# A change to a kernel

A Trainium2 kernel in raw Bass. Each change is traced through the code before it is run; then its result is given, and at the end why.

## The inputs

From the reference program:

~~~python
kernel_name = 'mk_perceiver_d2_seqx_r4_b472a0'
~~~

The reference program's inputs, by name, type and shape:

~~~text
x: float32 [1, 128, 256]
ctx_512: float32 [1, 12544, 128]
L0_xattn_Wq: float32 [256, 256]
L0_xattn_bq: float32 [256]
L0_xattn_Wk: float32 [128, 256]
L0_xattn_bk: float32 [256]
L0_xattn_Wv: float32 [128, 256]
L0_xattn_bv: float32 [256]
L0_xattn_Wo: float32 [256, 256]
L0_xattn_bo: float32 [256]
L0_attn_Wq: float32 [256, 1024]
L0_attn_Wk: float32 [256, 1024]
L0_attn_Wv: float32 [256, 1024]
L0_attn_Wo: float32 [1024, 256]
L0_attn_bo: float32 [256]
L0_ffn_ln_gamma: float32 [256]
L0_ffn_ln_beta: float32 [256]
L0_ffn_gate_w: float32 [8, 256]
L0_ffn_w1: float32 [8, 512, 256]
L0_ffn_w2: float32 [8, 256, 512]
L1_xattn_Wq: float32 [256, 256]
L1_xattn_Wkv: float32 [512, 128]
L1_xattn_Wo: float32 [256, 256]
L1_attn_Wq: float32 [256, 256]
L1_attn_Wk: float32 [256, 256]
L1_attn_Wv: float32 [256, 256]
L1_attn_Wu: float32 [256, 256]
L1_attn_Wo: float32 [256, 256]
L1_ffn_Wg: float32 [16, 256]
L1_ffn_We_gate: float32 [16, 128, 256]
L1_ffn_We_up: float32 [16, 128, 256]
L1_ffn_We_down: float32 [16, 256, 128]
L1_ffn_Ws_gate: float32 [512, 256]
L1_ffn_Ws_up: float32 [512, 256]
L1_ffn_Ws_down: float32 [256, 512]
L1_ffn_Wsg: float32 [1, 256]
~~~

## The kernel

This version passes the check below. Parts that the changes do not touch are left out, as marked.

~~~python
from contextlib import ExitStack
import concourse.bass as bass
import numpy as np
from concourse import mybir
F32 = mybir.dt.float32
BF16 = mybir.dt.bfloat16
ALU = mybir.AluOpType
ACT = mybir.ActivationFunctionType
AX = mybir.AxisListType
P = 128
D = 256
DC = D // P
CD = 128
KEYS = 12544
HEADS = 16
HD = D // HEADS
VW = HD + 1
TILES = KEYS // P
CHUNK = 1792
CHUNKS = KEYS // CHUNK
CT = CHUNK // P
UNIT = 448
UNITS = KEYS // UNIT
UPC = CHUNK // UNIT
GT = 7
GROUPS = TILES // GT
FIRST = CHUNKS + 1
GPC = CT // GT
GH = 8
BATCHES = 4
REST_SLOTS = 2
PREP = (("K", 0, 1), ("K", 1, 3), ("K", 2, 5), ("K", 3, 7), ("V", 0, 9), ("V", 1, 10), ("V", 2, 11), ("V", 3, 13))
FIRST_PREP = (("K", 0), ("K", 1), ("V", 0), ("K", 2), ("V", 1), ("K", 3), ("V", 2), ("V", 3))
V_TILES = ((0, 3), (3, 6), (6, 10), (10, 14))
V_BEFORE_MAX = 3
HALF_READ = 3
K_AT = {j: n for kind, n, j in PREP if kind == "K"}
V_AT = {j: n for kind, n, j in PREP if kind == "V"}
MAX_AHEAD = 6
EARLY = -(-MAX_AHEAD // UPC)
STACK = 6 * HD
QPART = (0, 0, 0, 1, 1, 2)
KROWS = ((0, 3), (48, 2), (80, 1))
SROWS = STACK + 3
LH, LD = 16, 64
LEPS = 1e-3
E0, F0 = 8, 512
E1, F1 = 16, 128
FS = 512
SLOTS1 = E1 + FS // F1
EPP = SLOTS1 // (GH // 2)
LN_EPS = 1e-5
_CONSTS = {"ident": P, "causal": P, "numsel": 2 * P - HD, "densel": 2 * P - HD, "blockdiag": P,
           "rev0": E0, "rev1": E1, "onecol": 31, "spread": LH * LD}
def _const_at(name):
    at = 0
    for n, w in _CONSTS.items():
        if n == name:
            return at, at + w
        at += w
# ... lines 61 to 63 left out
    def put(name, a):
        lo, hi = _const_at(name)
        out[:, lo:hi] = a
# ... lines 67 to 78 left out
def program(nc, a, out):
    ctx = ExitStack()
    with ctx:
        def sb(name, shape, dt=F32):
            return ctx.enter_context(nc.sbuf_tensor(name, shape, dt))
        sems = {}
        def sem(name):
            if name not in sems:
                sems[name] = ctx.enter_context(nc.semaphore(name))
            return sems[name]
        k_scratch = nc.dram_tensor("k_scratch", [2, HEADS, 3, HD, KEYS], BF16, kind="Internal").ap()
        v_scratch = nc.dram_tensor("v_scratch", [2 * HEADS, P, TILES * VW], F32, kind="Internal").ap()
        q_scratch = nc.dram_tensor("q_scratch", [2, 3, D, P], BF16, kind="Internal").ap()
        consts = sb("consts", [P, sum(_CONSTS.values())])
        def const(name):
            lo, hi = _const_at(name)
            return consts[:, lo:hi]
        ident, causal, blockdiag = const("ident"), const("causal"), const("blockdiag")
        numsel, densel, onecol, spread = const("numsel"), const("densel"), const("onecol"), const("spread")
# ... lines 98 to 113 left out
        attnT = sb("attnT", [P, DC, P])
        rden = sb("rden", [P, DC, P])
# ... lines 116 to 133 left out
        w2 = region_w[:, 0:32 * D].rearrange("p (f c) -> p f c", f=32)
# ... lines 135 to 137 left out
        o_heads = sb("o_heads", [P, HEADS, P])
        PARTS = CHUNK * 3 // 2
        VRING = GH * CT * VW
# ... lines 141 to 152 left out
        link = sb("link", [P, 8, P])
        linv = o_heads[:, 0:8, :].rearrange("p a b -> p (a b)")
        lin_oT = o_heads[:, 8:16, :]
        lin_aT = vbuf[:, :, :].rearrange("p a b -> p (a b)")[:, 0:LH * P].rearrange("p (h n) -> p h n", h=LH)
        lin_rd = probs[0:LH, 0, 0:P]
        w_kvu = sb("w_kvu", [P, DC, 3 * D])
        w_q2 = region_w[:, 15360:15872].rearrange("p (k n) -> p k n", k=DC)
        w_o2 = region_w[:, 15872:16384].rearrange("p (k n) -> p k n", k=DC)
        q2T = linq[:, 0:2, :]
        kvu = o_heads[:, 0:6, :].rearrange("p a b -> p (a b)")
        kvm = linq[:, 2:4, :]
        o2 = linq[:, 4:6, :].rearrange("p a b -> p (a b)")
        o2sq = linq[:, 6:8, :].rearrange("p a b -> p (a b)")
        o2T = link[:, 0:2, :]
        h1T = vbuf[:, :, :].rearrange("p a b -> p (a b)")[:, 0:20 * P].rearrange("p (e n) -> p e n", e=20)
        acc = link[:, 0:8, :].rearrange("p a b -> p (a b)").rearrange("p (s c) -> p s c", s=4)
        silu_g = probs[:, :, 0:4 * P]
        psum = ctx.enter_context(nc.psum_tensor("psum", [P, 8, 512], F32))
        bank = [psum[:, b, :] for b in range(8)]
        s_slots = [psum[:, 0:2, :].rearrange("p a b -> p (a b)"), psum[:, 2:4, :].rearrange("p a b -> p (a b)")]
        o_bank = bank[4]
        x_bank = bank[5]
        a_banks = [bank[6], bank[7]]
        block = ctx.enter_context(nc.Block())
        KREST_AHEAD, VBATCH_AHEAD = 2, BATCHES
        REDUCED_AHEAD = 2
        SPLIT_AHEAD = REST_SLOTS
        STORED_K, STORED_V = 16 * GH, 16
        def prep_use(p, c):
            return FIRST // 2 + CHUNKS * p + c - FIRST
        def halves(eng, layer, pair):
            for half in range(2):
                p = (2 * layer + half + 1) % 4
                some = lambda c: c if p else None
                first = half * (GH // 2)
                with eng.Fori(first, first + GH // 2 - 1) as i:
                    c = 2 * (i - first) + p % 2
                    pair(i, False, p, (some(c), some(c + 1)))
                pair(first + GH // 2 - 1, half == 1, p, (None if p % 2 else some(CHUNKS - 1), None))
        def batch_tiles(m):
            return range(*V_TILES[m])
        def once(eng, name, *pairs):
            for dst, src in pairs:
                eng.dma_start(dst, src).then_inc(sem(name), 16)
            return 16 * len(pairs)
        on_all = lambda v: v.rearrange("(a n) -> a n", a=1).broadcast_to([P, v.shape[0]])
        def vcols(buf, t):
            return vbuf[:, buf, t * VW:t * VW + 32]
        def stack(eng, layer, h, buf, cols, name):
            for row, parts in KROWS:
                rows = parts * HD
                eng.dma_start(kstack[row:row + rows, buf, cols],
                              k_scratch[layer, bass.ds(h, 1)].rearrange("a s d k -> (a s d) k")[0:rows, cols])\
                    .then_inc(sem(name), 16)
        @block.sync
        def _(sp):
# ... lines 209 to 211 left out
            def load_ctx(c, buf, half):
                at = half * (CHUNK // 2)
                sp.dma_start(ctx_buf[buf][:, at:at + CHUNK // 2],
                             a["ctxT"][:, bass.ds(c * CHUNK + at, CHUNK // 2)])\
                    .then_inc(sem(f"ctx_loaded{buf}_{half}"), 16)
            def store_k(p, c, g, buf):
                sp.wait_ge(sem("k_unit_split"), SPLIT_AHEAD + UPC * (g + 1))
                for h in range(GH):
                    sp.dma_start(k_scratch[p // 2, GH * (p % 2) + h, :, :, bass.ds(c * CHUNK, CHUNK)]
                                 .rearrange("s d k -> d s k"), k_parts[buf][h * HD:(h + 1) * HD])\
                        .then_inc(sem(f"k_stored{buf}"), 16)
            def store_v(p, c, g, buf):
                sp.wait_ge(sem("v_batch_done"), VBATCH_AHEAD + BATCHES * (g + 1))
                sp.dma_start(v_scratch[GH * p:GH * (p + 1), :, bass.ds(c * CT * VW, CT * VW)]
                             .rearrange("h p n -> p h n"),
                             v_ring[buf].rearrange("p h t c -> p h (t c)")).then_inc(sem(f"v_stored{buf}"), 16)
# ... lines 228 to 235 left out
            def stack_q(layer):
                sp.wait_ge(sem("q_split"), layer + 1)
                for g in range(DC):
                    sp.dma_start(q_scratch[layer, :, g * P:(g + 1) * P, :].rearrange("s r n -> r s n"), qp[:, g])\
                        .then_inc(sem("q_stored"), 16)
                sp.wait_ge(sem("q_stored"), 16 * DC * (layer + 1))
                for b, s in enumerate(QPART):
                    sp.dma_start(qstack[b * HD:(b + 1) * HD, :, :],
                                 q_scratch[layer, s].rearrange("(h d) n -> d h n", d=HD))\
                        .then_inc(sem("q_stacked"), 16)
            def after_chunk(p, c, g, buf, ahead=None):
                if ahead is not None:
                    sp.wait_ge(sem("v_in_psum"), BATCHES * (g + 1))
                    for half in range(2):
                        load_ctx(c + ahead, buf, half)
                store_k(p, c, g, buf)
                store_v(p, c, g, buf)
# ... lines 253 to 259 left out
            def load_k(layer, h, buf, c):
                stack(sp, layer, h, buf, slice(c * CHUNK, (c + 1) * CHUNK), f"k_loaded{buf}_{c}")
            def load_v(layer, h, buf):
                sp.dma_start(vbuf[:, buf, 0:TILES * VW],
                             v_scratch[bass.ds(layer * HEADS + h, 1)].rearrange("a p n -> p (a n)"))\
                    .then_inc(sem(f"v_loaded{buf}"), 16)
            def load_ones(buf):
                sp.dma_start(kstack[STACK:SROWS, buf, :], a["ones"]).then_inc(sem(f"ones_loaded{buf}"), 16)
            def second_stack_start(layer):
                for c in range(EARLY):
                    load_k(layer, 1, 1, c)
            after_chunk(0, CHUNKS - 1, CHUNKS - 1, 0, 2)
            sp.wait_ge(sem("v_in_psum"), BATCHES * FIRST)
            second_stack_start(0)
            for buf, uses in ((0, FIRST // 2), (1, FIRST // 2 - 1)):
# ... lines 275 to 279 left out
            def attention_loads(layer):
# ... lines 281 to 286 left out
                else:
                    store_v(3, 0, 3 * CHUNKS, 0)
                    store_k(3, 0, 3 * CHUNKS, 0)
                    sp.wait_ge(sem("k_in_psum"), UPC * (3 * CHUNKS + 1))
                    sp.wait_ge(sem("v_in_psum"), BATCHES * (3 * CHUNKS + 1))
                    for half in range(2):
                        load_ctx(1, 0, half)
# ... lines 294 to 304 left out
                def head(h, par, more, p, c, new_piece, extra=None):
                    g = CHUNKS * (p or 0) + c if p else None
                    for cc in range(CHUNKS):
                        if more:
                            sp.wait_ge(sem("scores_done"), (base + h) * GROUPS + GPC * (cc + 1))
                            if new_piece:
                                sp.wait_ge(sem("k_stored0"), STORED_K * (prep_use(new_piece, cc) + 2))
# ... lines 312 to 314 left out
                        if p and cc == 5 and not (isinstance(c, int) and c == CHUNKS - 1):
                            sp.wait_ge(sem("v_in_psum"), BATCHES * g + HALF_READ)
                            load_ctx(c + 1, 0, 0)
                        if extra and cc == 5:
                            extra()
                    if p:
                        if not (isinstance(c, int) and c == CHUNKS - 1):
                            sp.wait_ge(sem("v_in_psum"), BATCHES * (g + 1))
                            load_ctx(c + 1, 0, 1)
                        store_v(p, c, g, 0)
                    if more:
                        sp.wait_ge(sem("head_done"), base + h + 1)
                        if new_piece:
                            sp.wait_ge(sem("v_stored0"), STORED_V * (prep_use(new_piece, CHUNKS) + 1))
                        load_v(layer, h + 2, par)
                for half in range(2):
# ... lines 331 to 334 left out
                        def lin_in():
                            cols = bass.ds(n * (3072 // 4), 3072 // 4)
                            once(sp, "lin_weights_loaded",
                                 (lin_w[:, :, cols], a["lin_w"].rearrange("(k p) n -> p k n", p=P)[:, :, cols]))
                        def lin_out():
                            once(sp, "lin_weights_loaded",
                                 (lin_wo[:, bass.ds(2 * n, 2), :],
                                  a["lin_wo"].rearrange("(f p) c -> p f c", p=P)[:, bass.ds(2 * n, 2), :]))
                        def experts_in():
                            cols = bass.ds(n * EPP * P, EPP * P)
                            for s in range(2):
                                once(sp, "experts_loaded",
                                     (we_in[:, :, s, cols], a["we_in"][:, s, cols].rearrange("(k p) f -> p k f", p=P)))
                        def experts_out():
                            once(sp, "experts_loaded",
                                 (we_out[:, bass.ds(n * EPP, EPP), :],
                                  a["we_out"].rearrange("(e p) c -> p e c", p=P)[:, bass.ds(n * EPP, EPP), :]))
# ... lines 352 to 362 left out
                    beside = weights(i)
                    new_piece = p if half == 0 else None
                    head(2 * i, 0, half == 0, None if p % 2 else p, CHUNKS - 1, new_piece, beside[0])
                    if layer == 0 and half == 1:
                        sp.wait_ge(sem("k_stored0"), STORED_K * (prep_use(2, CHUNKS) + 1))
                        sp.wait_ge(sem("v_stored0"), STORED_V * (prep_use(2, CHUNKS) + 1))
                        once(sp, "w1_loaded", (w1[:, :, :], a["w1"].rearrange("(k p) n -> p k n", p=P)))
                    head(2 * i + 1, 1, half == 0, None, 0, new_piece, beside[1])
                    if layer == 1 and half == 0:
                        for part in range(2):
                            sp.wait_ge(sem(f"ctx_loaded0_{part}"), 16 * (prep_use(3, CHUNKS) + 1))
                        once(sp, "lin2_weights_loaded",
                             (w_q2, a["w_q2"].rearrange("(k p) n -> p k n", p=P)),
                             (w_o2, a["w_o2"].rearrange("(k p) n -> p k n", p=P)))
            attention_loads(0)
            sp.wait_ge(sem("head_done"), HEADS)
            load_ones(0)
            for c in range(CHUNKS):
                load_k(1, 0, 0, c)
            second_stack_start(1)
            w2_rows = a["w2"].rearrange("(f p) c -> p f c", p=P)
            sp.wait_ge(sem("lin_v_in_psum"), 2)
            once(sp, "w2_loaded", (w2[:, 0:24, :], w2_rows[:, 0:24, :]))
            sp.wait_ge(sem("block_out"), 2)
            once(sp, "w2_loaded", (w2[:, 24:32, :], w2_rows[:, 24:32, :]))
            for h in range(2):
                load_v(1, h, h)
            sp.wait_ge(sem("h0_in_psum"), E0)
            for half in range(2):
                load_ctx(0, 0, half)
            sp.wait_ge(sem("expert_in_psum"), E0)
            load_ones(1)
            stack_q(1)
            attention_loads(1)
            sp.wait_ge(sem("out_ready"), 1)
            sp.dma_start(out, xs[:, 6, :]).then_inc(sem("out_stored"), 16)
            sp.wait_ge(sem("out_stored"), 16)
        @block.tensor
        def _(pe):
            mm, tr = pe.matmul, pe.transpose
            def transpose_xhat(k, src, slot, b):
                for c in range(DC):
                    ins = tr(bank[b][:, c * P:(c + 1) * P], src[:, c * P:(c + 1) * P], ident)
                ins.then_inc(sem("xhatT_in_psum"), 1)
            def project_q(layer, par, b):
                for g in range(DC):
                    for c in range(DC):
                        ins = mm(bank[b][:, g * P:(g + 1) * P], wq[:, layer, c, g * P:(g + 1) * P],
                                 xhatT[:, par, c, :], start=(c == 0), stop=(c == DC - 1))
                ins.then_inc(sem("q_in_psum"), 1)
            pe.wait_ge(sem("kv_weights_loaded"), 64)
            def k_unit(p, buf, n, b):
                mm(b[:, 0:UNIT], wk[:, p * P:(p + 1) * P], ctx_buf[buf][:, n * UNIT:(n + 1) * UNIT],
                   start=True, stop=True).then_inc(sem("k_in_psum"), 1)
            def v_batch(p, buf, m, b):
                for k, t in enumerate(batch_tiles(m)):
                    ins = mm(b[:, k * P:(k + 1) * P], ctx_buf[buf][:, t * P:(t + 1) * P], wv[:, p * P:(p + 1) * P],
                             start=True, stop=True)
                ins.then_inc(sem("v_in_psum"), 1)
            def max_matmul(n, a_, qh, keys):
                pe.wait_ge(sem("unit_reduced"), REDUCED_AHEAD + n - 1)
                mm(a_banks[a_ % 2][:, 0:UNIT], qstack[0:STACK, bass.ds(qh, 1), :], keys, start=True, stop=True)\
                    .then_inc(sem("unit_in_psum"), 1)
            def first_stack_units(c, par, uses):
                pe.wait_ge(sem("q_stacked"), 96)
                pe.wait_ge(sem(f"first_stack_loaded{par}"), 48 * (uses + 1))
                for n in range(UPC):
                    max_matmul(UPC * c + n, n, 0, kstack[0:STACK, 0, bass.ds(c * CHUNK + n * UNIT, UNIT)])
            def first_prep(c, use, buf, stack=True, p=0):
                for kind, n in FIRST_PREP:
                    if kind == "K":
                        if n % 2 == 0:
                            pe.wait_ge(sem(f"ctx_loaded{buf}_{n // 2}"), 16 * (use + 1))
                        pe.wait_ge(sem("k_rest_done"), UPC * c + n + 1)
                        k_unit(p, buf, n, bank[n % 2])
                    else:
                        if stack and n == BATCHES - 1:
                            first_stack_units(c - 2, buf, use - 1)
                        pe.wait_ge(sem("v_batch_done"), BATCHES * c + n + 1)
                        v_batch(p, buf, n, bank[2 + n])
            first_prep(0, 0, 0, stack=False)
# ... lines 444 to 456 left out
            def chunk_before_layer1():
                g = 3 * CHUNKS
                for half in range(2):
                    pe.wait_ge(sem(f"ctx_loaded0_{half}"), 16 * (prep_use(3, 0) + 1))
                for m in range(BATCHES):
                    v_batch(3, 0, m, bank[4 + m])
                for n in range(UPC):
                    pe.wait_ge(sem("k_rest_done"), UPC * g + n + 1)
                    k_unit(3, 0, n, bank[2 + n % 2])
            def attention(layer):
                base = layer * HEADS
                def max_unit(h, par, a_, loads=None):
                    n = (base + h) * UNITS + a_
                    if a_ % UPC == 0:
                        pe.wait_ge(sem(f"k_loaded{par}_{a_ // UPC}"),
                                   48 * (layer * (HEADS // 2) + loads + (1 if par else 0)))
                    max_matmul(n, a_, h, kstack[0:STACK, par, a_ * UNIT:(a_ + 1) * UNIT])
                def max_row(h, par):
                    pe.wait_ge(sem("negmax_split"), base + h + 1)
                    tr(x_bank[96:99, 0:P // 2].bitcast(BF16), negparts[:, par, :], identb[:, :])\
                        .then_inc(sem("negmax_in_psum"), 1)
                def prep_beside(p, c, j):
                    g = CHUNKS * p + c
                    for at, (kind, n, beside) in enumerate(PREP):
                        if beside != j:
                            continue
                        if kind == "K" and n % 2 == 0:
                            pe.wait_ge(sem(f"ctx_loaded0_{n // 2}"), 16 * (prep_use(p, c) + 1))
                        if at == 0:
                            pe.wait_ge(sem("v_batch_done"), VBATCH_AHEAD + BATCHES * g)
                        elif PREP[at - 1][0] == "K":
                            pe.wait_ge(sem("k_rest_done"), KREST_AHEAD + UPC * g + PREP[at - 1][1] + 1)
                        else:
                            pe.wait_ge(sem("v_batch_done"), VBATCH_AHEAD + BATCHES * g + PREP[at - 1][1] + 1)
                        if kind == "K":
                            k_unit(p, 0, n, x_bank)
                        else:
                            v_batch(p, 0, n, x_bank)
                def scores(h, par, j):
                    if j == 0:
                        pe.wait_ge(sem("qstack_max_ready"), base + h + 1)
                        pe.wait_ge(sem(f"ones_loaded{par}"), 16 * (layer + 1))
                    for t in range(GT):
                        key = (j * GT + t) * P
                        ins = mm(s_slots[j % 2][:, t * P:(t + 1) * P], kstack[0:SROWS, par, key:key + P],
                                 qstack[0:SROWS, bass.ds(h, 1), :], start=True, stop=True)
                    ins.then_inc(sem("scores_done"), 1)
                def values(h, par, j, loads):
                    pe.wait_ge(sem("exp_done"), (base + h) * GROUPS + j + 1)
                    if j == 0:
                        pe.wait_ge(sem("o_copied"), base + h + 1)
                        pe.wait_ge(sem(f"v_loaded{par}"), 16 * (layer * (HEADS // 2) + loads + 1))
                        pe.wait_ge(sem("vbuf_padded"), layer + 1)
                    for t in range(GT):
                        tile, g = j * GT + t, (j * GT + t) % 4
                        ins = mm(o_bank[32 * g:32 * g + 32, 0:P], vcols(par, tile),
                                 probs[:, j % 2, t * P:(t + 1) * P], start=(tile < 4), stop=(tile >= TILES - 4))
                    if j == GROUPS - 1:
                        ins.then_inc(sem("head_done"), 1)
                pe.wait_ge(sem("k_rest_done"), KREST_AHEAD + UPC * (CHUNKS * (2 * layer + 1) + 1))
                pe.wait_ge(sem("v_batch_done"), VBATCH_AHEAD + BATCHES * (CHUNKS * (2 * layer + 1) + 1))
                pe.wait_ge(sem("q_stacked"), 96 * (layer + 1))
                if layer == 1:
# ... lines 520 to 525 left out
                def pair(i, last, p, chunks):
                    for par in range(2):
                        h = 2 * i + par
                        end = last and par == 1
                        for j in range(GROUPS):
                            if j == GROUPS - 2 and not end:
                                if chunks[par] is not None:
                                    pe.wait_ge(sem("v_batch_done"),
                                               VBATCH_AHEAD + BATCHES * (CHUNKS * p + chunks[par]) + V_BEFORE_MAX)
                                max_row(h + 1, 1 - par)
                            if j < GROUPS - 1:
                                scores(h, par, j + 1)
                            elif not end:
                                scores(h + 1, 1 - par, 0)
                            def unit(a_):
                                if a_ < UNITS and not end:
                                    max_unit(h + 1, 1 - par, a_, i + par)
                                elif a_ >= UNITS and not last:
                                    max_unit(h + 2, par, a_ - UNITS, i + 1)
                            unit(2 * j + MAX_AHEAD)
                            if chunks[par] is not None:
                                prep_beside(p, chunks[par], j)
                            unit(2 * j + 1 + MAX_AHEAD)
                            values(h, par, j, i)
                halves(pe, layer, pair)
                for g in range(DC):
                    for hh in range(8):
                        h = 8 * g + hh
                        pe.wait_ge(sem("o_copied"), 1 + base + h + 1)
                        lo = P - HD - HD * hh
                        mm(bank[g][:, 0:P], numsel[:, lo:lo + P], o_heads[:, h, :], start=(hh == 0), stop=(hh == 7))
                    for hh in range(8):
                        lo = P - HD - HD * hh
                        ins = mm(bank[2 + g][:, 0:P], densel[:, lo:lo + P], o_heads[:, 8 * g + hh, :],
                                 start=(hh == 0), stop=(hh == 7))
                    ins.then_inc(sem("o_gathered"), 1)
                pe.wait_ge(sem("attnT_ready"), layer + 1)
                pe.wait_ge(sem("mid_weights_loaded"), 16 * 11)
                for g in range(DC):
                    ins = mm(bank[6][:, 0:D], attnT[:, g, :], wo[:, layer, g, :], start=(g == 0), stop=(g == DC - 1))
                ins.then_inc(sem("block_out"), 1)
            def normed(k, b):
                pe.wait_ge(sem("xhat_ready"), k + 1 if k < 3 else k)
                transpose_xhat(k, xhat, 0, b)
            pe.wait_ge(sem("identb_ready"), 1)
            attention(0)
            normed(1, 0)
            pe.wait_ge(sem("lin_weights_loaded"), 32 * (GH // 2))
            pe.wait_ge(sem("xhatT_ready"), 2)
            for m in range(2):
                for f in range(8):
                    for c in range(DC):
                        ins = mm(bank[1 + 2 * m + f // 4][:, (f % 4) * P:(f % 4 + 1) * P],
                                 lin_w[:, c, 1024 * m + f * P:1024 * m + (f + 1) * P], xhatT[:, 1, c, :],
                                 start=(c == 0), stop=(c == DC - 1))
                    if f % 4 == 3:
                        ins.then_inc(sem("lin_qk_in_psum"), 1)
            for f in range(2):
                for c in range(DC):
                    ins = mm(bank[5 + f], xhatT[:, 1, c, :], lin_w[:, c, 2048 + 512 * f:2048 + 512 * (f + 1)],
                             start=(c == 0), stop=(c == DC - 1))
                ins.then_inc(sem("lin_v_in_psum"), 1)
# ... lines 588 to 617 left out
            pe.wait_ge(sem("w1_loaded"), 16)
            def expert_in0(e):
                b = 1 + e % 2
                if e >= 2:
                    pe.wait_ge(sem("h0_ready"), e - 1)
                for f in range(4):
                    for c in range(DC):
                        at = e * F0 + f * P
                        ins = mm(bank[b][:, f * P:(f + 1) * P], w1[:, c, at:at + P], xhatT[:, 0, c, :],
                                 start=(c == 0), stop=(c == DC - 1))
                ins.then_inc(sem("h0_in_psum"), 1)
            def gate_logits(w, n, b, par):
                for c in range(DC):
                    ins = mm(bank[b][:, 0:n], xhatT[:, par, c, :], w[:, c, :], start=(c == 0), stop=(c == DC - 1))
                ins.then_inc(sem("logits_in_psum"), 1)
            expert_in0(0)
            expert_in0(1)
            pe.wait_ge(sem("rn_ready"), 1)
            transpose_xhat(3, rn, 0, 3)
            pe.wait_ge(sem("xhatT_ready"), 4)
            gate_logits(gate0, E0, 0, 1)
            pe.wait_ge(sem("w2_loaded"), 32)
            for e in range(E0):
                if e >= 1 and e + 1 < E0:
                    expert_in0(e + 1)
                b = 4 + e % 4
                if e >= 4:
                    pe.wait_ge(sem("expert_mixed"), e - 3)
                pe.wait_ge(sem("h0_ready"), e + 1)
                for f in range(4):
                    ins = mm(bank[b][:, 0:D], h0T[:, 4 * e + f, :], w2[:, 4 * e + f, :], start=(f == 0), stop=(f == 3))
                ins.then_inc(sem("expert_in_psum"), 1)
            normed(4, 0)
            pe.wait_ge(sem("xhatT_ready"), 5)
            project_q(1, 0, 1)
            pe.wait_ge(sem("expert_mixed"), E0)
            chunk_before_layer1()
            attention(1)
            normed(5, 0)
            pe.wait_ge(sem("lin2_weights_loaded"), 32)
            pe.wait_ge(sem("xhatT_ready"), 6)
            for g in range(DC):
                for c in range(DC):
                    ins = mm(bank[1][:, g * P:(g + 1) * P], w_q2[:, c, g * P:(g + 1) * P], xhatT[:, 1, c, :],
                             start=(c == 0), stop=(c == DC - 1))
            ins.then_inc(sem("q2_in_psum"), 1)
# ... lines 664 to 690 left out
            def experts_in(r):
                if r >= 2:
                    pe.wait_ge(sem("h1_ready"), r - 1)
                for s in range(2):
                    for f in range(4):
                        for c in range(DC):
                            at = (4 * r + f) * P
                            ins = mm(bank[1 + 2 * (r % 2) + s][:, f * P:(f + 1) * P], we_in[:, c, s, at:at + P],
                                     xhatT[:, 0, c, :], start=(c == 0), stop=(c == DC - 1))
                    ins.then_inc(sem("gate_in_psum" if s == 0 else "up_in_psum"), 1)
            def experts_out(r):
                pe.wait_ge(sem("h1_ready"), r + 1)
# ... lines 703 to 722 left out
        def _(act):
            def std(k):
                act.wait_ge(sem("var_ready"), k + 1)
                act.activation(small[:, 10:11], small[:, 8:9], ACT.Sqrt).then_inc(sem("std_ready"), 1)
# ... lines 727 to 731 left out
            def first_part(p, g, use, buf, n, b):
                if n == 0:
                    act.wait_ge(sem(f"k_stored{buf}"), STORED_K * (use + 1))
                act.wait_ge(sem("k_in_psum"), UPC * g + n + 1)
                act.activation(k_parts[buf][:, 0, n * UNIT:(n + 1) * UNIT], b[:, 0:UNIT],
                               ACT.Identity, bias=bk[:, p:p + 1]).then_inc(sem("k1_done"), 1)
            def second_part(g, buf, n):
                act.wait_ge(sem("k_rest_done"), KREST_AHEAD + UPC * g + n + 1)
                act.activation(k_parts[buf][:, 1, n * UNIT:(n + 1) * UNIT], k_rest[:, n % REST_SLOTS, :], ACT.Copy)\
                    .then_inc(sem("k2_done"), 1)
            def two_parts(p, g, use, buf, banks):
                for n in range(UPC):
                    first_part(p, g, use, buf, n, banks[n % 2])
                    if n:
                        second_part(g, buf, n - 1)
                second_part(g, buf, UPC - 1)
            def first_stack(c, par, uses):
                act.wait_ge(sem(f"k_stored{par}"), STORED_K * (uses + 1))
                stack(act, 0, 0, 0, bass.ds(c * CHUNK, CHUNK), f"first_stack_loaded{par}")
            def first_prep(c, use, buf, p=0):
                two_parts(p, c, use, buf, bank[0:2])
                first_stack(c - 1, 1 - buf, use + buf)
# ... lines 754 to 760 left out
            def attention(layer):
                base = layer * HEADS
                def exp_group(h, j):
                    act.wait_ge(sem("scores_done"), (base + h) * GROUPS + j + 1)
                    act.activation(probs[:, j % 2, :], s_slots[j % 2][:, 0:GT * P], ACT.Exp)\
                        .then_inc(sem("exp_done"), 1)
                def put_max(h, par):
                    act.wait_ge(sem("negmax_in_psum"), base + h + 1)
                    act.activation(qstack[96:99, bass.ds(h, 1), :],
                                   x_bank[96:99, 0:P // 2].bitcast(BF16), ACT.Copy)\
                        .then_inc(sem("qstack_max_ready"), 1)
                def copy_out(h, par):
                    act.wait_ge(sem("head_done"), base + h + 1)
                    if layer == 0:
                        act.wait_ge(sem("v_stored1"), STORED_V * (FIRST // 2 + 1))
                    ins = act.activation(o_heads[:, bass.ds(h, 1), :], o_bank[:, 0:P], ACT.Copy)
                    ins.then_inc(sem("o_copied"), 1)
                if layer == 0:
                    act.sem_inc(sem("o_copied"), 1)
# ... lines 780 to 835 left out
            def cast(dst, src):
                return pool.tensor_tensor(dst, src, unity[:, :].broadcast_to(list(src.shape)), ALU.mult)
            pool.memset(unity[:, :], 1.0).then_inc(sem("unity_ready"), 1)
            pool.wait_ge(sem("unity_ready"), 1)
            def split_unit(g, buf, n, both=True):
                cols = slice(n * UNIT, (n + 1) * UNIT)
                rest = k_rest[:, n % REST_SLOTS, :]
                if both:
                    pool.wait_ge(sem("k_rest_done"), KREST_AHEAD + UPC * g + n + 1)
                    cast(k_parts[buf][:, 1, cols], rest).then_inc(sem("k2_done"), 1)
                pool.wait_ge(sem("k2_done"), UPC * g + n + 1)
                pool.tensor_tensor(k_parts[buf][:, 2, cols], rest, k_parts[buf][:, 1, cols], ALU.subtract)\
                    .then_inc(sem("k_unit_split"), 1)
# ... lines 849 to 853 left out
            def split_max(h, par, layer):
                n = layer * HEADS + h
                pool.wait_ge(sem("negmax_ready"), n + 1)
                cast(negparts[:, par, 0:1], negmax[:, par]).then_inc(sem("split_step"), 1)
                pool.wait_ge(sem("split_step"), 3 * n + 1)
                pool.tensor_tensor(negrest[:, par], negmax[:, par], negparts[:, par, 0:1], ALU.subtract)\
                    .then_inc(sem("split_step"), 1)
                pool.wait_ge(sem("split_step"), 3 * n + 2)
                cast(negparts[:, par, 1:2], negrest[:, par]).then_inc(sem("split_step"), 1)
                pool.wait_ge(sem("split_step"), 3 * n + 3)
                pool.tensor_tensor(negparts[:, par, 2:3], negrest[:, par], negparts[:, par, 1:2], ALU.subtract)\
                    .then_inc(sem("negmax_split"), 1)
# ... lines 866 to 869 left out
                def pair(i, last, p, chunks):
                    for par in range(2):
                        if chunks[par] is not None:
                            for n in range(UPC):
                                split_unit(CHUNKS * p + chunks[par], 0, n)
                        if not (last and par == 1):
                            split_max(2 * i + par + 1, 1 - par, layer)
                halves(pool, layer, pair)
        @block.vector
        def _(dve):
            steps = [0]
            def after(ins):
                ins.then_inc(sem("dve_step"), 1)
                steps[0] += 1
                dve.wait_ge(sem("dve_step"), steps[0])
            def stats(k, src):
                after(dve.bn_stats(small[:, 0:6], src))
                after(dve.bn_aggr(small[:, 6:8], small[:, 0:6]))
                dve.tensor_scalar(small[:, 8:9], small[:, 7:8], LN_EPS, None, ALU.add)\
                    .then_inc(sem("var_ready"), 1)
                dve.wait_ge(sem("std_ready"), k + 1)
                after(dve.reciprocal(small[:, 11:12], small[:, 10:11]))
            def layernorm(k, src):
                stats(k, src)
                dve.tensor_scalar(xhat[:, :], src, small[:, 6:7], small[:, 11:12], ALU.subtract, ALU.mult)\
                    .then_inc(sem("xhat_ready"), 1)
            def copy_xhatT(k, par, b):
                dve.wait_ge(sem("xhatT_in_psum"), k + 1)
                dve.tensor_copy(xhatT[:, par].rearrange("p c n -> p (c n)"), bank[b][:, 0:D])\
                    .then_inc(sem("xhatT_ready"), 1)
# ... lines 900 to 922 left out
            dve.sem_inc(sem("unit_reduced"), REDUCED_AHEAD)
            dve.sem_inc(sem("k_rest_done"), KREST_AHEAD)
            dve.sem_inc(sem("v_batch_done"), VBATCH_AHEAD)
# ... lines 926 to 928 left out
            def k_remainder(p, g, buf, n, b):
                dve.wait_ge(sem("k_unit_split"), UPC * g + n + 1)
                dve.wait_ge(sem("k1_done"), UPC * g + n + 1)
                dve.scalar_tensor_tensor(k_rest[:, n % REST_SLOTS, :], b[:, 0:UNIT], bk[:, p:p + 1],
                                         k_parts[buf][:, 0, n * UNIT:(n + 1) * UNIT],
                                         ALU.add, ALU.subtract).then_inc(sem("k_rest_done"), 1)
            def v_to_ring(p, g, use, buf, m, b):
                if m == 0:
                    dve.wait_ge(sem(f"v_stored{buf}"), STORED_V * (use + 1))
                tiles = batch_tiles(m)
                nt = len(tiles)
                dve.wait_ge(sem("v_in_psum"), BATCHES * g + m + 1)
                dve.tensor_tensor(
                    v_ring[buf][:, :, tiles[0]:tiles[0] + nt, 0:HD].rearrange("p h t d -> p t h d"),
                    b[:, 0:nt * P].rearrange("p (t h d) -> p t h d", h=GH, d=HD),
                    bv[:, p * P:(p + 1) * P].rearrange("p (a h d) -> p a h d", a=1, d=HD)
                    .broadcast_to([P, nt, GH, HD]), ALU.add).then_inc(sem("v_batch_done"), 1)
            def reduce_scores(n, par, u, b):
                dve.wait_ge(sem("unit_in_psum"), n + 1)
                dve.tensor_reduce(maxima[:, par, bass.ds(u, 1)], b[:, 0:UNIT], AX.X, ALU.max)\
                    .then_inc(sem("unit_reduced"), 1)
            def reduce_first_stack(c):
                for n in range(UPC):
                    reduce_scores(UPC * c + n, 0, UPC * c + n, a_banks[n % 2])
            def first_prep(c, use, buf, stack=True, p=0):
                for kind, n in FIRST_PREP:
                    if kind == "K":
                        k_remainder(p, c, buf, n, bank[n % 2])
                    else:
                        if stack and n == BATCHES - 1:
                            reduce_first_stack(c - 2)
                        v_to_ring(p, c, use, buf, n, bank[2 + n])
# ... lines 961 to 972 left out
            def chunk_before_layer1():
                for m in range(BATCHES):
                    v_to_ring(3, 3 * CHUNKS, prep_use(3, 0), 0, m, bank[4 + m])
                for n in range(UPC):
                    k_remainder(3, 3 * CHUNKS, 0, n, bank[2 + n % 2])
            def attention(layer):
                base = layer * HEADS
                def reduce_unit(h, par, u):
                    n = (base + h) * UNITS + u
                    reduce_scores(n, par, u, a_banks[u % 2])
                    if u == UNITS - 1:
                        dve.wait_ge(sem("unit_reduced"), REDUCED_AHEAD + n + 1)
                        dve.tensor_reduce(negmax[:, par], maxima[:, par], AX.X, ALU.max, negate=True)\
                            .then_inc(sem("negmax_ready"), 1)
                if layer == 1:
                    chunk_before_layer1()
                for u in range(UNITS - UPC if layer == 0 else 0, UNITS):
                    reduce_unit(0, 0, u)
                for u in range(MAX_AHEAD):
                    reduce_unit(1, 1, u)
                def pair(i, last, p, chunks):
                    for par in range(2):
                        h = 2 * i + par
                        for j in range(GROUPS):
                            for q in (2 * j, 2 * j + 1):
                                u = q + MAX_AHEAD
                                if u < UNITS and not (last and par == 1):
                                    reduce_unit(h + 1, 1 - par, u)
                                elif u >= UNITS and not last:
                                    reduce_unit(h + 2, par, u - UNITS)
                                if chunks[par] is None:
                                    continue
                                c = chunks[par]
                                if q % 2 and j in K_AT:
                                    k_remainder(p, CHUNKS * p + c, 0, K_AT[j], x_bank)
                                if q % 2 == 0 and j in V_AT:
                                    v_to_ring(p, CHUNKS * p + c, prep_use(p, c), 0, V_AT[j], x_bank)
                halves(dve, layer, pair)
                dve.wait_ge(sem("o_gathered"), 2 * layer + 2)
                after(dve.reciprocal(rden[:, :, :], psum[:, 2:4, 0:P]))
                dve.tensor_tensor(attnT[:, :, :], psum[:, 0:2, 0:P], rden[:, :, :], ALU.mult)\
                    .then_inc(sem("attnT_ready"), 1)
            def add_block(k, b, res, dst):
                dve.wait_ge(sem("block_out"), k)
                after(dve.tensor_tensor(dst, bank[b][:, 0:D], res, ALU.add))
            attention(0)
            dve.wait_ge(sem("mid_weights_loaded"), 16 * 11)
            after(dve.tensor_tensor(xb[:, 0, :], xs[:, 0, :], bias_rows[:, 0, :], ALU.add))
            add_block(1, 6, xb[:, 0, :], xs[:, 1, :])
            layernorm(1, xs[:, 1, :])
            dve.tensor_tensor(xb[:, 1, :], xs[:, 1, :], bias_rows[:, 1, :], ALU.add).then_inc(sem("xb_ready"), 1)
            copy_xhatT(1, 1, 0)
            for n in range(4):
                dve.wait_ge(sem("lin_qk_in_psum"), n + 1)
                dst = (linq, link)[n // 2][:, 4 * (n % 2):4 * (n % 2) + 4, :]
                dve.tensor_scalar(dst, bank[1 + n].rearrange("p (f n) -> p f n", f=4), 0.0, LEPS, ALU.max, ALU.add)\
                    .then_inc(sem("lin_qk_ready"), 1)
            by_parity = lin_aT.rearrange("p (f r) n -> p r f n", r=2)
            for f in range(2):
                dve.wait_ge(sem("lin_scores_in_psum"), f + 1)
                for r in range(2):
                    dve.tensor_tensor(by_parity[:, r, 4 * f:4 * f + 4, :],
                                      bank[1 + 2 * r + f].rearrange("p (f n) -> p f n", f=4),
                                      causal.rearrange("p (a n) -> p a n", a=1).broadcast_to([P, 4, P]), ALU.mult)\
                        .then_inc(sem("lin_aT_ready"), 1)
            dve.wait_ge(sem("lin_sums_in_psum"), 1)
            dve.reciprocal(lin_rd, bank[0][0:LH, 0:P]).then_inc(sem("lin_rsum_ready"), 1)
            dve.wait_ge(sem("lin_av_in_psum"), 1)
            for f in range(2):
                dve.wait_ge(sem("lin_spread_ready"), f + 1)
                dve.tensor_tensor(lin_oT[:, 4 * f:4 * f + 4, :], bank[5 + f].rearrange("p (f n) -> p f n", f=4),
                                  linq[:, 4 * f:4 * f + 4, :], ALU.mult).then_inc(sem("lin_oT_ready"), 1)
            dve.wait_ge(sem("xb_ready"), 1)
            add_block(2, 7, xb[:, 1, :], xs[:, 2, :])
# ... lines 1047 to 1069 left out
            def mix(n, e, b, res, dst):
                dve.wait_ge(sem("expert_in_psum"), n + 1)
                dve.scalar_tensor_tensor(dst, bank[b][:, 0:D], gates[:, 6, e:e + 1], res, ALU.mult, ALU.add)\
                    .then_inc(sem("expert_mixed"), 1)
                dve.wait_ge(sem("expert_mixed"), n + 1)
# ... lines 1075 to 1100 left out
            dve.tensor_scalar(q2T, bank[1][:, 0:D].rearrange("p (g n) -> p g n", g=DC), 0.0, HD ** -0.5,
                              ALU.max, ALU.mult).then_inc(sem("q2_ready"), 1)
            dve.wait_ge(sem("kv_outer_in_psum"), 1)
            for g in range(DC):
                dve.tensor_tensor(kvm[:, g, :], bank[4 + g][:, 0:P], blockdiag, ALU.mult).then_inc(sem("kvm_ready"), 1)
            dve.wait_ge(sem("o2_in_psum"), 1)
            raw = acc[:, 2, :]
# ... lines 1108 to 1117 left out
            dve.wait_ge(sem("u2_ready"), 1)
            dve.tensor_tensor(o2, o2, kvu[:, 2 * D:3 * D], ALU.mult).then_inc(sem("o2_ready"), 1)
            dve.wait_ge(sem("o2T_in_psum"), 1)
            dve.tensor_copy(o2T.rearrange("p c n -> p (c n)"), bank[0][:, 0:D]).then_inc(sem("o2T_ready"), 1)
# ... lines 1122 to 1125 left out
            def gated(r):
                dve.wait_ge(sem("silu_done"), r + 1)
                dve.wait_ge(sem("up_in_psum"), r + 1)
                dve.tensor_tensor(h1T[:, 4 * r:4 * r + 4, :], silu_g[:, r % 2, :].rearrange("p (f n) -> p f n", f=4),
                                  bank[2 + 2 * (r % 2)].rearrange("p (f n) -> p f n", f=4), ALU.mult)\
                    .then_inc(sem("h1_ready"), 1)
# ... lines 1132 to 1138 left out
            dve.scalar_tensor_tensor(xs[:, 6, :], bank[7][:, 0:D], small[:, 14:15], acc[:, (E1 - 1) % 2, :],
                                     ALU.mult, ALU.add).then_inc(sem("out_ready"), 1)
def kernel(**inputs):
    import concourse.bacc as bacc
# ... lines 1143 to 1167 left out
    for name, x in arrays.items():
# ... lines 1169 to 1171 left out
        t = nc.dram_tensor(f"in_{name}", x.shape, mybir.dt.from_np(x.dtype), kind="ExternalInput").ap()
        aps[name] = t.bitcast(BF16) if name == "ones" else t
    out = nc.dram_tensor("out", (P, D), F32, kind="ExternalOutput").ap()
# ... lines 1175 to 1178 left out
~~~

## The check

Each version is built for the chip and then run in the instruction-level simulator with its race detector on. The run must end, and the outputs must be finite and agree with the reference within bounds. A version can fail by a data race, a semaphore race, a deadlock, NaN or inf, wrong values, a read of memory that it has not written, or a refusal by the build. The simulator fills memory that was never written with NaN and refuses most reads of bytes that still belong to an earlier tile. The race detector takes semaphore waits and drains, with what follows from them, as order. Queue order serves between TensorE's matmuls and transposes, except in the row-tile case below; on another engine it does not order a compute instruction's write after an earlier compute instruction's read, whatever the distance. It also counts as data races, when nothing orders them, two engines on one PSUM bank and 32-partition quadrant, reads included; two matmuls from different row tiles of one tiling mode into one bank and quadrant; and two Pool instructions in which different Q7 cores both read or both write the same 16 partitions, the cores being counted from each operand's start partition. A wait on an engine's compute instruction covers its earlier compute instructions. Most reads of SBUF or PSUM bytes last written under another tensor's name are refused, padding included.

## Change 1, to the kernel above

~~~diff
--- before.py
+++ after.py
@@ -31,6 +31,8 @@
 REST_SLOTS = 2
 PREP = (("K", 0, 1), ("K", 1, 3), ("K", 2, 5), ("K", 3, 7), ("V", 0, 9), ("V", 1, 10), ("V", 2, 11), ("V", 3, 13))
 FIRST_PREP = (("K", 0), ("K", 1), ("V", 0), ("K", 2), ("V", 1), ("K", 3), ("V", 2), ("V", 3))
+GATHERS = ([(h, den) for h in range(8) for den in (0, 1)] + [(h, 1) for h in range(8, HEADS - 1)]
+           + [(h, 0) for h in range(8, HEADS - 1)])
 V_TILES = ((0, 3), (3, 6), (6, 10), (10, 14))
 V_BEFORE_MAX = 3
 HALF_READ = 3
@@ -173,6 +175,7 @@
         o_bank = bank[4]
         x_bank = bank[5]
         a_banks = [bank[6], bank[7]]
+        num_banks, den_banks = (bank[6], bank[7]), (bank[7], bank[5])
         block = ctx.enter_context(nc.Block())
         KREST_AHEAD, VBATCH_AHEAD = 2, BATCHES
         REDUCED_AHEAD = 2
@@ -382,9 +385,9 @@
             second_stack_start(1)
             w2_rows = a["w2"].rearrange("(f p) c -> p f c", p=P)
             sp.wait_ge(sem("lin_v_in_psum"), 2)
-            once(sp, "w2_loaded", (w2[:, 0:24, :], w2_rows[:, 0:24, :]))
+            once(sp, "w2_start_loaded", (w2[:, 0:24, :], w2_rows[:, 0:24, :]))
             sp.wait_ge(sem("block_out"), 2)
-            once(sp, "w2_loaded", (w2[:, 24:32, :], w2_rows[:, 24:32, :]))
+            once(sp, "w2_end_loaded", (w2[:, 24:32, :], w2_rows[:, 24:32, :]))
             for h in range(2):
                 load_v(1, h, h)
             sp.wait_ge(sem("h0_in_psum"), E0)
@@ -547,21 +550,28 @@
                                 prep_beside(p, chunks[par], j)
                             unit(2 * j + 1 + MAX_AHEAD)
                             values(h, par, j, i)
+                            if end:
+                                n = len(GATHERS)
+                                for at in range(j * n // GROUPS, (j + 1) * n // GROUPS):
+                                    gather(*GATHERS[at])
+                def gather(h, den):
+                    g, hh = h // 8, h % 8
+                    if h == 0 and not den:
+                        pe.wait_ge(sem("mid_weights_loaded"), 16 * 11)
+                        pe.wait_ge(sem("unit_reduced"), REDUCED_AHEAD + (base + HEADS) * UNITS)
+                    if h == 8 and not den:
+                        pe.wait_ge(sem("attnT_ready"), DC * layer + 1)
+                    pe.wait_ge(sem("o_copied"), 1 + base + h + 1)
+                    lo = P - HD - HD * hh
+                    ins = mm((den_banks if den else num_banks)[g][:, 0:P], (densel if den else numsel)[:, lo:lo + P],
+                             o_heads[:, h, :], start=(hh == 0), stop=(hh == 7))
+                    if den and hh == 7:
+                        ins.then_inc(sem("o_gathered"), 1)
                 halves(pe, layer, pair)
+                for den in range(2):
+                    gather(HEADS - 1, den)
                 for g in range(DC):
-                    for hh in range(8):
-                        h = 8 * g + hh
-                        pe.wait_ge(sem("o_copied"), 1 + base + h + 1)
-                        lo = P - HD - HD * hh
-                        mm(bank[g][:, 0:P], numsel[:, lo:lo + P], o_heads[:, h, :], start=(hh == 0), stop=(hh == 7))
-                    for hh in range(8):
-                        lo = P - HD - HD * hh
-                        ins = mm(bank[2 + g][:, 0:P], densel[:, lo:lo + P], o_heads[:, 8 * g + hh, :],
-                                 start=(hh == 0), stop=(hh == 7))
-                    ins.then_inc(sem("o_gathered"), 1)
-                pe.wait_ge(sem("attnT_ready"), layer + 1)
-                pe.wait_ge(sem("mid_weights_loaded"), 16 * 11)
-                for g in range(DC):
+                    pe.wait_ge(sem("attnT_ready"), DC * layer + g + 1)
                     ins = mm(bank[6][:, 0:D], attnT[:, g, :], wo[:, layer, g, :], start=(g == 0), stop=(g == DC - 1))
                 ins.then_inc(sem("block_out"), 1)
             def normed(k, b):
@@ -636,8 +646,9 @@
             transpose_xhat(3, rn, 0, 3)
             pe.wait_ge(sem("xhatT_ready"), 4)
             gate_logits(gate0, E0, 0, 1)
-            pe.wait_ge(sem("w2_loaded"), 32)
             for e in range(E0):
+                if e in (0, 6):
+                    pe.wait_ge(sem("w2_start_loaded" if e == 0 else "w2_end_loaded"), 16)
                 if e >= 1 and e + 1 < E0:
                     expert_in0(e + 1)
                 b = 4 + e % 4
@@ -1008,10 +1019,11 @@
                                 if q % 2 == 0 and j in V_AT:
                                     v_to_ring(p, CHUNKS * p + c, prep_use(p, c), 0, V_AT[j], x_bank)
                 halves(dve, layer, pair)
-                dve.wait_ge(sem("o_gathered"), 2 * layer + 2)
-                after(dve.reciprocal(rden[:, :, :], psum[:, 2:4, 0:P]))
-                dve.tensor_tensor(attnT[:, :, :], psum[:, 0:2, 0:P], rden[:, :, :], ALU.mult)\
-                    .then_inc(sem("attnT_ready"), 1)
+                for g in range(DC):
+                    dve.wait_ge(sem("o_gathered"), DC * layer + g + 1)
+                    after(dve.reciprocal(rden[:, g, :], den_banks[g][:, 0:P]))
+                    dve.tensor_tensor(attnT[:, g, :], num_banks[g][:, 0:P], rden[:, g, :], ALU.mult)\
+                        .then_inc(sem("attnT_ready"), 1)
             def add_block(k, b, res, dst):
                 dve.wait_ge(sem("block_out"), k)
                 after(dve.tensor_tensor(dst, bank[b][:, 0:D], res, ALU.add))
~~~

### Trace

1. The diff, hunk by hunk.
 - `GATHERS`: an order of (head, den) pairs.
 - `num_banks` = (6, 7) and `den_banks` = (7, 5) replace banks 0, 1 and 2, 3 for the gathers.
 - Sync: `w2_loaded` becomes `w2_start_loaded` and `w2_end_loaded`.
 - TensorE `pair` and `gather`: 30 gathers move into the last head, two remain after `halves`. The waits on `mid_weights_loaded`, `unit_reduced`, `attnT_ready` and `o_copied` are placed anew, and the `wo` matmul waits per g.
 - Expert loop: the w2 wait is split over e = 0 and e = 6.
 - VectorE: reciprocal and product per g, with `attnT_ready` counted twice per layer.

2. GATHERS by hand. Heads 0..7 with den 0, 1 give indices 0..15. (8..14, den) are 16..22 and (8..14, num) are 23..29, so n = 30. GROUPS = 98 / 7 = 14. Group j takes 30j//14 up to 30(j+1)//14: j = 0 takes 0, 1; j = 7 takes 15, 16; j = 13 takes 27..29. Then `gather(HEADS - 1, den)` runs den 0, then den 1. All 32 gathers occur once, and within each bank hh runs 0..7, with start at hh 0 and stop at hh 7. `gather` is defined before `halves` calls `pair`, so the name exists.

3. Are the copied heads ready? `values(15, ...)` at j = 0 waits `o_copied` >= base + 16. The counter starts one ahead, so that is the copy of head 14. Each gather also waits 1 + base + h + 1, and head 15 is gathered only after its values. The counts are met by earlier instructions, so this placement causes no cycle.

4. Banks 6 and 7 also hold the max units. In head 15 `end` and `last` are true, so `unit` emits nothing. The last unit, a_ = 27 of head 15, is emitted in head 14 at j = 10 (2·10 + 1 + 6 = 27). Its reduction brings `unit_reduced` to REDUCED_AHEAD + (base + 16)·28, the exact value that `gather(0, 0)` awaits before the first write to bank 6 and then bank 7. Both banks are free.

5. Reuse of bank 7: den of g = 0, then num of g = 1. `o_gathered` first rises at (7, 1), after (7, 0) in TensorE order. VectorE takes the reciprocal from bank 7, multiplies from bank 6 and raises `attnT_ready` to DC·layer + 1. (8, 0) is index 23 and waits for that value before it overwrites bank 7. For g = 1, (15, 0) precedes (15, 1), so the second increment covers both. VectorE then reads banks 5 and 7 while `wo` writes bank 6, whose reader finished before `attnT_ready`. Layer 1 expects 3 and 4, which matches two increments per layer.

6. Bank 5 is `x_bank`, new as a gather target. Which accesses precede (8, 1), its first write at index 16, group j = 7 of head 15? One is the negated-max transpose for head 15, read by ScalarE in `put_max`. `scores(15, ..., 0)` waits `qstack_max_ready` >= base + 16 in head 14 at j = 13, so that read is ordered. The other is the preparation work.

7. Preparation in layer 0, half 1: p = (0 + 1 + 1) % 4 = 2. The Fori trips i = 4, 5, 6 use chunks (0, 1), (2, 3), (4, 5). The final call gives `some(CHUNKS - 1)` = 6 to par 0, because p % 2 is 0, and None to par 1. Head 14 therefore prepares chunk 6, g = 14 + 6 = 20. PREP puts ("V", 3) at j = 13: TensorE writes four 128-column tiles of x_bank there, and VectorE reads them in `v_to_ring(..., 3, x_bank)` at q = 26, raising `v_batch_done` to 4 + 4·20 + 4 = 88.

8. Does a TensorE wait cover that read before (8, 1)?
 - The wait before `max_row` has V_BEFORE_MAX = 3, so it reaches 87 and covers batches 0..2 only.
 - The wait in `prep_beside` for V 3 is also for batch 2: 4 + 80 + 2 + 1 = 87.
 - `prep_beside` at = 0 of a next chunk would demand batch 3, but head 15 has no chunk.
 - `unit_reduced` in `gather(0, 0)` is satisfied by VectorE work at j = 10, q = 21 of head 14. The V 3 read comes later in the VectorE program (q = 26), and a wait covers only earlier instructions.
 - `attnT_ready` would cover it, since VectorE issues that product after all of `halves`. But the line is `if h == 8 and not den:`, index 23, seven gathers after (8, 1).
 - `o_copied` comes from ScalarE's `copy_out`, whose printed waits are `head_done` and, in layer 0, the fixed count `v_stored1` >= 16·(4 + 1), about buffer 1 of the first preparation.

9. Is there an indirect path? Sync's `store_v` for g = 20 waits for 88. After head 14 it waits `v_stored0` and issues the w1 load, and later perhaps weight pieces. `w1_loaded` is awaited by TensorE only before the experts. `exp_done` in head 15 depends on `scores_done`, and the printed Pool work for chunk 6 concerns K only. `mid_weights_loaded` is the one other new wait: its issue is in left-out lines. It could order the read only if those loads were issued after this store, which no printed line shows. ScalarE's `pair` is left out as well.

10. Did the removed code need such a wait? It gathered into banks 0..3, whose earlier readers are the exps, covered by `exp_done`. Bank 5 was next written by the linear block's `lin_v` matmuls, after `attnT_ready` and `xhatT_ready`. So the old order came from VectorE's later work, and moving the target to bank 5 loses it.

11. Layer 1 for the same spot: half 1 gives p = (2 + 1 + 1) % 4 = 0, so `some` returns None and no chunk is prepared. Half 0's batches are followed by many VectorE instructions TensorE waits on. Only layer 0 is exposed.

12. The w2 split: start loads f 0..23, which experts 0..5 read; e = 6 reads rows 24..27 and waits `w2_end_loaded` first. Each semaphore has one DMA of 16. The end load waits `block_out` >= 2, met before the experts. This closes.

13. Later uses of the banks: bank 0 for `normed(1, 0)` follows the last `exp_done`, and bank 4 follows the `o_copied` wait of head 15. `rden` is read only after `after(...)`. VectorE's operands have one PSUM input each, which is legal.

14. Weighing. Counts, banks 6 and 7 and the w2 split hold. The remaining fault is in layer 0: VectorE's read of batch 3 of chunk 6 in bank 5, and the write of gather (8, 1) into the same bank and quadrants, have no printed wait between them. The gap of about seven groups makes a real overlap unlikely, so values would likely be right, but the detector takes waits, not distance, as order, and VectorE and TensorE on one PSUM bank count. A hidden wait in ScalarE's `pair` or behind the mid weights is the only escape. The forecast is a data race.

Verdict before the run: it fails with a data race (chance of passing: 19 in 100).

### Result

The version failed with a data race.

~~~text
PsumBankConflict: PSUM bank conflict (core 0): PE WRITE(psum) and the earlier DVE READ(psum) both use PSUM bank 5, partitions 0-31, and nothing orders them: the earlier instruction is DVE instruction #650 and engine PE is only synchronized with DVE instructions through #649.
Prior Instruction I-11451 : DVE TensorTensor wait:S[v_in_psum]>=84 out=[dt.float32@region_w_set+12842:[[16384, 128], [17, 4], [238, 8], [1, 16]]] in=[dt.float32@psum_set+2560:[[4096, 128], [1, 512]], dt.float32@bv_set+256:[[512, 128], [0, 4], [1, 128]]] op=AluOpType.add  update:S[v_batch_done]++1
Current Instruction I-4948 :  PE Matmult wait:S[o_copied]>=10 out=[dt.float32@psum_set+2560:[[4096, 128], [1, 128]]] in=[dt.float32@o_heads_set+1024:[[2048, 128], [1, 128]], dt.float32@consts_set+608:[[1943, 128], [1, 128]]] start_tensor_calc=True stop_tensor_calc=False tile_size=(128, 128) tile_position=(0, 0) 
~~~

## Trying a fix

Steps 7 and 8 found it: the prior DVE TensorTensor waits `v_in_psum` >= 84 = 4·20 + 3 + 1, batch 3 of chunk g = 20; the PE Matmult waits `o_copied` >= 10, `gather(8, 1)`. PE is synchronized through DVE #649, the bank 5 read is #650. TensorE must wait for that batch's `v_batch_done`.

~~~diff
--- before.py
+++ after.py
@@ -560,4 +560,6 @@
                         pe.wait_ge(sem("mid_weights_loaded"), 16 * 11)
                         pe.wait_ge(sem("unit_reduced"), REDUCED_AHEAD + (base + HEADS) * UNITS)
+                    if h == 8 and den:
+                        pe.wait_ge(sem("v_batch_done"), VBATCH_AHEAD + BATCHES * CHUNKS * (3 + layer))
                     if h == 8 and not den:
                         pe.wait_ge(sem("attnT_ready"), DC * layer + 1)
~~~

The new wait reaches 4 + 28·3 = 88 in layer 0, the increment of the named read, and 4 + 28·4 = 116 in layer 1, where all 28 chunks are prepared by half 0. Neither increment needs a later TensorE instruction, so no cycle arises, and later increments follow on VectorE. ScalarE's maximum read is already covered. The remaining risk is a second fault among the left-out lines or the moved waits, which looks small. Chance of passing: 88 in 100.

The patched version passed the check.

The run confirms that the `v_batch_done` wait before `gather(8, 1)` clears the race and brings no deadlock; the patched version was not run on a chip. The patch cures the fault. It holds the gathers from index 16 on until VectorE has read batch 3, which writing bank 5 requires; in layer 1 the wait for 116 repeats an order that already stands. The move of the gathers into the last head stays.

## Why change 1 failed

The rule is the check's: accesses of two engines to one PSUM bank and 32-partition quadrant need an order between them, from semaphore waits or drains or from what follows from these. Before the change the gathers used banks 0 to 3, and the next write to bank 5 came only after VectorE's later work.

The Trainium skill's PSUM page says simultaneous access raises `PSUM_COLLISION` and the hardware does not arbitrate. The hazard is real, but the read lies about seven groups earlier, so whether a chip would overlap is open (not run).

The trace in hindsight. Steps 7 and 8 hold and decided it. Step 9 rested on left-out lines, ScalarE's `pair` and the issue of the mid weights; the message settles that doubt, since TensorE was synchronized with VectorE only through #649. The patched version adds only the wait in `gather`, so the closings on banks 6 and 7 and the w2 split stand in it.

To carry over. When accumulation moves to another PSUM bank or earlier in the program, list the last read or write of that bank, in the same quadrants, on every other engine. Then check that the order before the first new write covers that access. A wait does so if it reaches the access's own increment or one that is ordered after the access, but not if it reaches only the one before it.
